# A change to a kernel

A Trainium2 kernel in raw Bass. Each change is traced through the code before it is run; then its result is given, and at the end why.

## The inputs

The reference program's inputs, by name, type and shape:

~~~text
L0_attn_a_x: float32 [8, 1024, 128]
L0_attn_a_Wqkv: float32 [384, 128]
L0_attn_a_bqkv: float32 [384]
L0_attn_a_gq: float32 [128]
L0_attn_a_gk: float32 [128]
L0_attn_a_Wout: float32 [128, 128]
L0_attn_a_bout: float32 [128]
L0_attn_a_gout: float32 [128]
L0_attn_b_time_decay: float32 [128]
L0_attn_b_time_first: float32 [128]
L0_attn_b_time_mix_k: float32 [1, 1, 128]
L0_attn_b_time_mix_v: float32 [1, 1, 128]
L0_attn_b_time_mix_r: float32 [1, 1, 128]
L0_attn_b_Wk: float32 [128, 128]
L0_attn_b_Wv: float32 [128, 128]
L0_attn_b_Wr: float32 [128, 128]
L0_attn_b_Wo: float32 [128, 128]
L0_ffn_Wr: float32 [8, 128]
L0_ffn_br: float32 [8]
L0_ffn_Wl1: float32 [8, 128, 512]
L0_ffn_bl1: float32 [8, 512]
L0_ffn_Wl2: float32 [8, 256, 128]
L0_ffn_bl2: float32 [8, 128]
L0_ffn_biases_N: float32 [8]
~~~

## The kernel

This version passes the check below. Parts that the changes do not touch are left out, as marked.

~~~python
from contextlib import ExitStack
import concourse.bass as bass
from concourse import mybir
F32 = mybir.dt.float32
F32R = mybir.dt.float32r
BF16 = mybir.dt.bfloat16
I32 = mybir.dt.int32
U32 = mybir.dt.uint32
ALU = mybir.AluOpType
ACT = mybir.ActivationFunctionType
AX = mybir.AxisListType
P = 128
BATCH, SEQ, D = 8, 1024, 128
TOKENS = BATCH * SEQ
TPC = 4
CHUNK = TPC * P
HALVES = SEQ // CHUNK
# ... lines 18 to 20 left out
NE, TOPK, HID = 8, 2, 256
HCH = HID // P
ROW_W = D + 2
NO_RESULT = TOKENS * TOPK
# ... lines 25 to 33 stand in the diff
LN_EPS, RMS_EPS, LIN_EPS = 1e-5, 1.1920929e-07, 1e-6
NO_PAST = -1e38
B_QKV, B_OUT = 0, 3 * D
B_ALL = B_OUT + D
K_ID, K_TRI, K_BLOCK = 0, P, 2 * P
# ... lines 39 to 46 left out
def program(nc, x, cosine, sine, consts, w_qkv, w_out, g_qk, g_qk_swapped, g_out, bias_cols, w_router,
            router_rows, w_up, w_down, up_bias, down_bias, channel, w_k, w_v, w_r, w_o, out):
    with ExitStack() as ctx:
        def sb(name, shape, dt=F32):
            return ctx.enter_context(nc.sbuf_tensor(name, shape, dt))
        def sem(name):
            return ctx.enter_context(nc.semaphore(name))
        def sem2(name):
            return [sem(f"{name}{c}") for c in range(HALVES)]
        def dram(name, shape, dt=F32):
            return nc.dram_tensor(name, shape, dt).ap()
# ... lines 58 to 64 stand in the diff
        wout_sb = sb("wout_sb", [P, D])
        wrouter_sb = sb("wrouter_sb", [P, NE])
# ... lines 67 to 73 stand in the diff
        gout_sb = sb("gout_sb", [P, D])
        rope_c = sb("rope_c", [P, SEQ // P, 2 * D])
        rope_s = sb("rope_s", [P, SEQ // P, 2 * D])
# ... lines 77 to 94 left out
        ident = k_sb[:, K_ID:K_ID + P]
# ... lines 96 to 112 left out
        rstd2 = halves("rstd2_", [P, TPC])
        hffn_t = halves("hffn_t", [P, CHUNK])
# ... lines 115 to 121 stand in the diff
        kf, onorm = ([a[:, 1 + c * CHUNK:1 + (c + 1) * CHUNK].rearrange("p (j d) -> p j d", d=D) for c in range(HALVES)]
                     for a in (num, den))
# ... lines 124 to 160 left out
        ntile_i = sb("ntile_i", [P, NE], I32)
# ... lines 162 to 166 left out
        tail_i = sb("tail_i", [P, NE], I32)
        last_row = sb("last_row", [P, 1])
        expert_all = sb("expert_all", [P, LOADED])
# ... lines 170 to 178 stand in the diff
        final_out = xsum + xmid
        hseq = sb("hseq", [P, 1 + SEQ])
        top = sb("top", [P, 1 + SEQ])
# ... lines 182 to 185 left out
        rwkv = squares[:].rearrange("p a j n -> p (a j n)")
        hmix_t = halves("hmix_t", [P, CHUNK])
# ... lines 188 to 200 stand in the diff
                      for a in (hseq, top, num, den) for i in range(HALVES)])
        final_y = back_x + [expo[:, i, :].rearrange("p (m d) -> p m d", d=D) for i in range(2)]
        banks = ctx.enter_context(nc.psum_tensor("banks", [P, 8, CHUNK], F32))
        bank = [banks[:, i, :] for i in range(8)]
        tiles4 = lambda a: a.rearrange("p (j n) -> p j n", j=TPC)
        ps_half = [bank[0], bank[1]]
        ps_small = bank[2]
        ps_vk = bank[3]
        ps_turn = [bank[4], bank[5]]
        ps_qkv = [bank[6], bank[7]]
        ps_den = [ps_turn[c][:, 0:TPC * HEADS].rearrange("p (j h) -> p j h", j=TPC) for c in range(HALVES)]
# ... lines 212 to 219 stand in the diff
        ps_k, ps_v = pair(4), pair(6)
        consts_in, weights_in, rope_in, experts_in = sem("consts_in"), sem("weights_in"), sem("rope_in"), sem("experts_in")
        bias_in, split_out, rows_in, rows_zero = sem("bias_in"), sem("split_out"), sem("rows_in"), sem("rows_zero")
        dve_step, act_step, place_step = sem("dve_step"), sem("act_step"), sem("place_step")
        setup_done, split_done = sem("setup_done"), sem("split_done")
# ... lines 225 to 227 left out
        qkv_done, qkv_taken, qkdev_ready, qkrstd_ready, rotated_ready = (
            sem("qkv_done"), sem("qkv_taken"), sem2("qkdev_ready"), sem2("qkrstd_ready"), sem2("rotated_ready"))
        kf_ready, qf_ready, qf_turned, qft_ready = sem2("kf_ready"), sem2("qf_ready"), sem2("qf_turned"), sem2("qft_ready")
        vk_ready, state_ready, res_ready = sem("vk_ready"), sem("state_ready"), sem("res_ready")
# ... lines 232 to 236 left out
        score_ready, member_ready, rank_ready = sem("score_ready"), sem("member_ready"), sem("rank_ready")
        place_ready = sem("place_ready")
        queued = sem2("queued")
# ... lines 240 to 252 stand in the diff
        k_ready, v_ready, r_ready = sem("k_ready"), sem("v_ready"), sem("r_ready")
        past_expo, past_ex, now_expo, gap_ready, now_ex, er_ready = (
            sem("past_expo"), sem("past_ex"), sem("now_expo"), sem("gap_ready"), sem("now_ex"), sem("er_ready"))
        ev_ready = sem("ev_ready")
        xold_copied = sem2("xold_copied")
        rwkv_ready, mixed_ready = sem2("rwkv_ready"), sem2("mixed_ready")
        final_in, out_stored = ([sem(f"{name}{i}") for i in range(RING)] for name in ("final_in", "out_stored"))
        final_x_in = sem("final_x_in")
        final_weighted, final_first, final_ready = sem("final_weighted"), sem("final_first"), sem("final_ready")
        block = ctx.enter_context(nc.Block())
# ... lines 263 to 287 stand in the diff
            for c in range(HALVES):
                sp.dma_start(xin[c][:], rows(x, c)).then_inc(x_loaded[c], 16)
            for group, loaded in ((FIRST_USED, consts_in), (ROPE, rope_in), (WEIGHTS, weights_in)):
                for dst, src in group:
                    sp.dma_start(dst, src).then_inc(loaded, 16)
            for c in range(HALVES):
                sp.dma_start(xold[c][:], rows(x, c)).then_inc(xold_loaded[c], 16)
            for dst, src in EXPERTS:
                sp.dma_start(dst, src).then_inc(experts_in, 16)
            def load_results(chunk, dst, loaded):
                rows_of = result_dram[bass.ds(chunk * (CHUNK * TOPK), CHUNK * TOPK), :]
                sp.dma_start(dst.rearrange("p (j k) d -> p j k d", k=TOPK),
                             rows_of.rearrange("(j p k) d -> p j k d", p=P, k=TOPK)).then_inc(loaded, 16)
            def store(c, m, dst, row):
                sp.wait_ge(xres_ready[c], m)
                sp.dma_start(rows(dst, row * HALVES + c), xres[c][:]).then_inc(x_stored[c], 16)
            def tails(f):
                sp.wait_ge(tail_ready, f + 1)
                for e in range(NE):
                    row = sp.value_load(tail_i[0:1, e:e + 1], min_val=0, max_val=NE * REGION - XROWS)
                    sp.dma_start(queue_dram[bass.ds(row, XROWS), :].rearrange("(h p) w -> p h w", p=P),
                                 tail_rows[:, None, :].to_broadcast([P, XPARTS, ROW_W])).then_inc(tails_queued, 16)
            def experts(f):
                tails(f)
                for c in range(HALVES):
                    sp.wait_ge(queued[c], 16 + SCATTERS * BATCH * (f + 1))
                sp.wait_ge(tails_queued, 16 * NE * (f + 1))
                sp.wait_ge(table_ready, f + 1)
# ... lines 316 to 330 stand in the diff
            def next_residual(m):
                for c in range(HALVES):
                    store(c, m, x1_dram, m - 1)
                    sp.dma_start(xold[c][:], rows(x, m * HALVES + c)).then_inc(xold_loaded[c], 16)
            for c in range(HALVES):
                sp.wait_ge(h_ready[c], 1)
                sp.dma_start(xin[c][:], rows(x, HALVES + c)).then_inc(x_loaded[c], 16)
            with sp.Fori(1, BATCH - 1) as m:
                for c in range(HALVES):
                    sp.wait_ge(h_ready[c], m + 1)
                    sp.dma_start(xin[c][:], rows(x, m * HALVES + (HALVES + c))).then_inc(x_loaded[c], 16)
                next_residual(m)
            next_residual(BATCH - 1)
            for c in range(HALVES):
                store(c, BATCH, x1_dram, BATCH - 1)
                sp.wait_ge(x_stored[c], 16 * (BATCH + 1))
                sp.dma_start(xin[c][:], rows(x1_dram, c)).then_inc(x_loaded[c], 16)
            experts(FIRST)
            def load_sums(m):
                for c in range(HALVES):
                    sp.wait_ge(xsum_ready[c], m)
                    sp.dma_start(xin[c][:], rows(x1_dram, m * HALVES + c)).then_inc(x_loaded[c], 16)
                    load_results(m * HALVES + c, back_x[c], results_in[c])
            load_sums(1)
            with sp.Fori(BATCH + 1, 2 * BATCH - 1) as m:
# ... lines 356 to 358 left out
            for c in range(HALVES):
                store(c, 2 * BATCH - 1, x3_dram, BATCH - 2)
# ... lines 361 to 367 stand in the diff
            def load_final(i, chunk):
                load_results(chunk, final_y[i], final_in[i])
            def store_final(i, chunk):
                sp.dma_start(rows(out, chunk), final_out[i][:]).then_inc(out_stored[i], 16)
            for i in range(RING):
                load_final(i, i)
            with sp.Fori(1, CHUNKS // RING) as n:
                for i in range(RING):
                    sp.wait_ge(final_ready, n * RING + (i + 1 - RING))
                    load_final(i, n * RING + i)
                    store_final(i, n * RING + (i - RING))
            for i in range(RING):
                sp.wait_ge(final_ready, CHUNKS - RING + i + 1)
                store_final(i, CHUNKS - RING + i)
            for i in range(RING):
                sp.wait_ge(out_stored[i], 16 * (CHUNKS // RING + 1))
        @block.gpsimd
        def _(pool):
            def scatter(m):
                pool.wait_ge(place_ready, m)
                pool.sem_inc(place_taken, 1)
                for c in range(HALVES):
                    for j in range(TPC):
                        for k in range(TOPK):
                            at = (c * TPC + j) * TOPK + k
                            nc.gpsimd.indirect_dma_start(
# ... lines 394 to 407 stand in the diff
            pool.wait_ge(split_out, 3 * 16)
            pool.wait_ge(rows_zero, 1)
            pool.dma_start(bias_rows[0:3, :], split_dram).then_inc(rows_in, 16)
# ... lines 411 to 420 stand in the diff
            def combine(c, m):
                pool.wait_ge(x_loaded[c], m * 16 + 16 * BATCH)
                pool.wait_ge(weighted[c], m)
                y = back_x[c].rearrange("p (j k) d -> p j k d", k=TOPK)
                nc.gpsimd.tensor_tensor(xsum[c][:], xin[c][:], y[:, :, 0, :], ALU.add).then_inc(first_added[c], 1)
                pool.wait_ge(first_added[c], m)
                nc.gpsimd.tensor_tensor(xsum[c][:], xsum[c][:], y[:, :, 1, :], ALU.add).then_inc(xsum_ready[c], 1)
            def next_sums(m):
                for c in range(HALVES):
                    pool.wait_ge(xold_copied[c], m)
                    pool.wait_ge(h_ready[c], m + BATCH)
                    pool.sem_inc(place_taken, 1)
# ... lines 433 to 443 left out
        def _(act):
# ... lines 445 to 452 left out
            def deviations(c, m, var, moment, dev, ready):
                act.wait_ge(var[c], m)
                nc.scalar.activation(dev[c][:], moment[c][:, :, 1], ACT.Sqrt, bias=ln_eps[:, 0:1]).then_inc(ready[c], 1)
# ... lines 456 to 491 left out
            def attention(done, turned, ahead):
# ... lines 493 to 519 left out
                if done is not None:
                    for c in both:
                        copy_turned(c, done, h2_turned, ps_half[c], hffn_t[c][:], h2t_ready)
                if ahead is not None:
                    for c in both:
                        norms(c, ahead)
            def plan(f):
                if f == FIRST:
                    act.wait_ge(weights_in, 16 * len(WEIGHTS))
                    nc.scalar.activation(exp_decay[:], ch_sb[:, V_DECAY:V_DECAY + 1], ACT.Exp)
                act.wait_ge(gate_in, f + 1)
# ... lines 531 to 562 stand in the diff
                last.then_inc(done, 1)
            def weight(m):
                nc.scalar.activation(gate[:].rearrange("p (j k) -> p j k", k=TOPK),
                                     gate_all[:, bass.ds(m * BT - BT, BT), :], ACT.Copy).then_inc(gate_taken, 1)
                act.wait_ge(gate_taken, m)
                for c in range(HALVES):
                    act.wait_ge(results_in[c], m * 16)
                    weigh(back_x[c], gate[:, c * TPC * TOPK:(c + 1) * TPC * TOPK], weighted[c])
                act.wait_ge(weighted[HALVES - 1], m)
            def weight_final(n):
                nc.scalar.activation(gate4[:].rearrange("p (j k) -> p j k", k=TOPK),
                                     gate_all[:, bass.ds(n * (RING * TPC) - RING * TPC, RING * TPC), :], ACT.Copy).then_inc(gate_taken, 1)
# ... lines 575 to 579 left out
            def way_in(m):
# ... lines 581 to 584 left out
                for c in range(HALVES):
                    act.wait_ge(h_turned[c], m)
                    nc.scalar.activation(hseq[:, 1 + c * CHUNK:1 + (c + 1) * CHUNK], ps_turn3, ACT.Copy).then_inc(ht_ready[c], 1)
            def keep_sums(m, before):
                for c in range(HALVES):
                    act.wait_ge(xsum_ready[c], m)
                    if before is not None:
                        act.wait_ge(mixed_ready[c], before)
                    nc.scalar.activation(xmid[c][:], xsum[c][:], ACT.Copy).then_inc(xold_copied[c], 1)
            def exponentials(m):
                act.wait_ge(past_expo, m)
                nc.scalar.activation(expo[:, 2:4, :], expo[:, 2:4, :], ACT.Exp).then_inc(past_ex, 1)
                act.wait_ge(now_expo, m)
                nc.scalar.activation(expo[:, 0, :], gap, ACT.Relu)
                nc.scalar.activation(expo[:, 1, :], gap, ACT.Relu, scale=-1.0).then_inc(gap_ready, 1)
# ... lines 600 to 648 left out
        def _(pe):
# ... lines 650 to 653 left out
            def bias(dst, column, width, stop):
# ... lines 655 to 706 left out
            def attention(done, turned, ahead):
# ... lines 708 to 712 left out
                if done is not None:
                    for c in both:
                        pe.wait_ge(attn_ready[c], done)
# ... lines 716 to 723 left out
                if ahead is not None:
                    for c in both:
                        pe.wait_ge(h_ready[c], ahead)
# ... lines 727 to 730 left out
                if done is not None:
                    for c in both:
                        turn_for_router(c, done)
                    scores(done)
                if turned is not None:
                    read_state(turned)
                if done is not None:
                    ranks(done)
            def plan(f):
# ... lines 740 to 784 stand in the diff
                    if c:
                        pe.wait_ge(ht_ready[0], m)
                    turn(ps_turn3, hmix[c]).then_inc(h_turned[c], 1)
            def project(dst, i, halves=range(HALVES)):
                for c in halves:
                    part = dst[:, c * CHUNK:(c + 1) * CHUNK]
                    nc.tensor.matmul(part, wnow_sb[:, i, :], hseq[:, 1 + c * CHUNK:1 + (c + 1) * CHUNK], start=True, stop=False)
                    last = nc.tensor.matmul(part, wpast_sb[:, i, :], hseq[:, c * CHUNK:(c + 1) * CHUNK], start=False, stop=True)
# ... lines 793 to 797 left out
            def mixing(m, ahead):
# ... lines 799 to 806 left out
                for c in both:
                    pe.wait_ge(rwkv_ready[c], m - BATCH)
                    for j in range(TPC):
                        tile = slice(c * CHUNK + j * P, c * CHUNK + (j + 1) * P)
                        done = nc.tensor.matmul(tiles4(ps_half[c])[:, j, :], rwkv[:, tile], wo_sb[:], start=False, stop=(j == TPC - 1))
                    done.then_inc(mixed_ready[c], 1)
# ... lines 813 to 847 left out
        def _(dve):
# ... lines 849 to 910 left out
            def choose(m, f):
                at = m * BT - (1 + f * BATCH) * BT
# ... lines 913 to 933 left out
            def place(m):
# ... lines 935 to 939 left out
                nc.vector.tensor_tensor(picked[:], onehot[:], place8[:, :, None, :].to_broadcast([P, BT, TOPK, NE]), ALU.mult).then_inc(place_step, 1)
                dve.wait_ge(place_step, m * PLACE_STEPS - 1)
                nc.vector.tensor_reduce(place_f[:], picked[:], AX.X, ALU.add).then_inc(place_step, 1)
                dve.wait_ge(place_step, m * PLACE_STEPS)
                nc.vector.tensor_copy(place_i[:], place_f[:].rearrange("p j k -> p (j k)")).then_inc(place_ready, 1)
            def plan(f):
# ... lines 946 to 967 left out
                settle(nc.vector.tensor_tensor(row_g, row_f, tile_at[0:1], ALU.add))
                nc.vector.tensor_scalar(tile_row[:], row_g, last_row[0:1, :], None, ALU.min).then_inc(table_ready, 1)
                settle(nc.vector.tensor_reduce(top_all[:], score_all[:], AX.X, ALU.max))
                nc.vector.tensor_tensor(small_a, score_all[:], top_all[:, :, None].to_broadcast([P, TILES, NE]), ALU.subtract).then_inc(gate_in, 1)
                dve.wait_ge(gate_exp, f + 1)
                if f == FIRST:
                    nc.vector.tensor_scalar(w_sb[:], exp_decay[:], -1.0, None, ALU.mult)
                settle(nc.vector.tensor_tensor(big, onehot_all[:], small_a[:, :, None, :].to_broadcast([P, TILES, TOPK, NE]), ALU.mult))
                settle(nc.vector.tensor_reduce(gate_w[:], big, AX.X, ALU.add))
# ... lines 977 to 1033 stand in the diff
                    nc.vector.reciprocal(qk_rstd[c][:], qk_dev[c][:]).then_inc(qkrstd_ready[c], 1)
            def rotate(c, m):
                dve.wait_ge(qkv_taken, m * BT + ((c + 1) * TPC - BT))
                at = slice(c * TPC, (c + 1) * TPC)
                nc.vector.tensor_tensor(rotated[c][:], qkv[c][:, :, 0:2 * D], rope_c[:, at, :], ALU.mult)
                pairs = lambda a: a.rearrange("p j (m r) -> p j m r", r=2)
                a, s, o = pairs(qkv[c][:, :, 0:2 * D]), pairs(rope_s[:, at, :]), pairs(rope2[:])
                for r in range(2):
                    last = nc.vector.tensor_tensor(o[:, :, :, r], a[:, :, :, 1 - r], s[:, :, :, r], ALU.mult)
                settle(last)
                nc.vector.tensor_tensor(rotated[c][:], rotated[c][:], rope2[:], ALU.add).then_inc(rotated_ready[c], 1)
                dve.wait_ge(rotated_ready[c], m)
            def divide(m):
# ... lines 1047 to 1052 left out
                for c in both:
                    need(settled[c])
                    nc.vector.tensor_tensor(heads(attn[c][:]), heads(tiles4(ps_half[c])),
                                            rden[c][:, :, :, None].to_broadcast([P, TPC, HEADS, DH]), ALU.mult).then_inc(attn_ready[c], 1)
            def residual(m):
# ... lines 1058 to 1065 left out
                for c in both:
# ... lines 1067 to 1069 left out
                    nc.vector.tensor_tensor(xres[c][:], onorm[c][:], xold[c][:], ALU.add).then_inc(xres_ready[c], 1)
# ... lines 1071 to 1102 left out
            before, after = slice(0, SEQ), slice(1, 1 + SEQ)
# ... lines 1104 to 1125 left out
            def outputs(row, num_done, den_done):
# ... lines 1127 to 1136 left out
                for c in both:
                    part = slice(c * CHUNK, (c + 1) * CHUNK)
# ... lines 1139 to 1175 left out
            for half in range(2):
                cols = slice(half * D, (half + 1) * D)
# ... lines 1178 to 1183 left out
            for i in range(3):
                nc.vector.tensor_scalar(wnow_sb[:, i, :], wkvr_sb[:, i, :], ch_sb[:, V_MIXK + i:V_MIXK + i + 1], None, ALU.mult)
                nc.vector.tensor_scalar(wpast_sb[:, i, :], wkvr_sb[:, i, :], mix_left[:, i:i + 1], None, ALU.mult)
# ... lines 1187 to 1192 left out
            for c in range(HALVES):
# ... lines 1194 to 1199 stand in the diff
            with dve.Fori(1, BATCH - 1) as m:
                attention(m, m + 1, m + 2)
            attention(BATCH - 1, BATCH, None)
            attention(BATCH, None, None)
            plan(FIRST)
            experts(FIRST)
# ... lines 1206 to 1219 left out
            for chunk in range(CHUNKS):
# ... lines 1221 to 1230 left out
                nc.vector.tensor_tensor(final_out[i][:], final_out[i][:], y[:, :, 1, :], ALU.add).then_inc(final_ready, 1)
def kernel(**inputs):
# ... lines 1233 to 1240 left out
    at = lambda name: a["L0_attn_a_" + name]
# ... lines 1242 to 1250 left out
    part, feature = np.arange(P), np.arange(D)
# ... lines 1252 to 1285 left out
~~~

## The check

Each version is built for the chip and then run in the instruction-level simulator with its race detector on. The run must end, and the outputs must be finite and agree with the reference within bounds. A version can fail by a data race, a semaphore race, a deadlock, NaN or inf, wrong values, a read of memory that it has not written, or a refusal by the build. The simulator fills memory that was never written with NaN and refuses most reads of bytes that still belong to an earlier tile.

## Change 1, to the kernel above

~~~diff
--- before.py
+++ after.py
@@ -25,9 +25,13 @@
 XPARTS = 2
 XROWS = XPARTS * P
 REGION = TOKENS + XROWS
-STEP = 8
+STEP = 12
 XTILES = -(-(TOKENS * TOPK // XROWS + NE - 1) // STEP) * STEP
-LOADED = XTILES + STEP
+SLOTS = 6
+LOADED = XTILES
+ROUNDS = XTILES // STEP
+WSLOTS = 4
+UPS = 3
 RES_W = D + HEADS
 BT = HALVES * TPC
 RING = 4
@@ -58,7 +62,7 @@
         x1_dram = dram("x1_dram", [TOKENS, D])
         x3_dram = dram("x3_dram", [TOKENS, D])
         queue_dram = dram("queue_dram", [NE * REGION, ROW_W])
-        result_dram = dram("result_dram", [NO_RESULT + P + STEP, D])
+        result_dram = dram("result_dram", [NO_RESULT + P + SLOTS, D])
         split_dram = dram("split_dram", [3, B_ALL], BF16)
         k_sb = sb("k_sb", [P, K_ALL])
         wqkv_sb = sb("wqkv_sb", [P, 3 * D])
@@ -67,7 +71,6 @@
         up_bias_sb = sb("up_bias_sb", [P, NE * 2 * HCH])
         down_bias_sb = sb("down_bias_sb", [P, NE * D])
         rows_sb = sb("rows_sb", [P, 2 * NE])
-        up_hi = sb("up_hi", [P, NE * 2 * HID], F32R)
         wdown_sb = sb("wdown_sb", [P, NE * HCH * D])
         gqk_sb = sb("gqk_sb", [P, 2 * D])
         gqks_sb = sb("gqks_sb", [P, 2 * D])
@@ -115,7 +118,7 @@
         qkv = halves("qkv", [P, TPC, 3 * D + 1])
         with nc.sbuf_tensor("rotated0", [P, TPC, 2 * D], F32) as rotated0, nc.sbuf_tensor("rotated1", [P, TPC, 2 * D], F32) as rotated1:
             rotated = [rotated0, rotated1]
-        tile_up = [sb(f"tile_up{i}", [P, 2, 2 * HID], F32R) for i in range(2)]
+        tile_up = [sb(f"tile_up{i}", [P, 2 * HID]) for i in range(WSLOTS)]
         rope2 = sb("rope2", [P, TPC, 2 * D])
         num = sb("num", [P, 1 + SEQ])
         den = sb("den", [P, 1 + SEQ])
@@ -170,9 +173,9 @@
         row_f, row_g = (out_squares[:].rearrange("p j n -> p (j n)")[0:1, i * LOADED:(i + 1) * LOADED] for i in range(2))
         tile_row = sb("tile_row", [1, LOADED], I32)
         tile_expert = sb("tile_expert", [1, LOADED], I32)
-        xtile = [sb(f"xtile{i}", [P, XPARTS, ROW_W]) for i in range(STEP)]
-        result_row = [sb(f"result_row{i}", [P, XPARTS], I32) for i in range(STEP)]
-        ytile = [sb(f"ytile{i}", [P, XPARTS, D]) for i in range(STEP)]
+        xtile = [sb(f"xtile{i}", [P, XPARTS, ROW_W]) for i in range(SLOTS)]
+        result_row = [sb(f"result_row{i}", [P, XPARTS], I32) for i in range(SLOTS)]
+        ytile = [sb(f"ytile{i}", [P, XPARTS, D]) for i in range(SLOTS)]
         back_x = [qkv[c][:].rearrange("p j n -> p (j n)")[:, 0:TPC * TOPK * D].rearrange("p (m d) -> p m d", d=D) for c in range(HALVES)]
         gate = sb("gate", [P, BT * TOPK])
         gate4 = sb("gate4", [P, RING * TPC * TOPK])
@@ -188,13 +191,10 @@
         qf, attn = halves("qf", [P, TPC, D]), halves("attn", [P, TPC, D])
         qf_t, attn_t = halves("qf_t", [P, CHUNK]), halves("attn_t", [P, CHUNK])
         pair2 = lambda name, shape, dt: [sb(f"{name}{i}", shape, dt) for i in range(2)]
-        xt_parts = pair2("xt_parts", [P, 2, XROWS], F32R)
-        gated = pair2("gated", [P, HCH, XROWS], F32)
+        xt = pair2("xt", [P, XROWS], F32)
+        gated = [sb(f"gated{i}", [P, HCH, XROWS]) for i in range(UPS)]
         tile_bias = [sb(f"tile_bias{i}", [P, 2 * HCH]) for i in range(STEP)]
-        with nc.sbuf_tensor("expo", [P, 4, SEQ], F32) as expo:
-            pass
-        up_lo = sb("up_lo", [P, NE * 2 * HID], F32R)
-        up_raw = expo[:].rearrange("p a n -> p (a n)")
+        expo = sb("expo", [P, 4, SEQ])
         final_x = ([a.rearrange("p (j d) -> p j d", d=D) for t in (rope_c, rope_s) for a in
                     (t[:].rearrange("p j n -> p (j n)")[:, i * CHUNK:(i + 1) * CHUNK] for i in range(TPC))]
                    + [a[:, 1 + i * CHUNK:1 + (i + 1) * CHUNK].rearrange("p (j d) -> p j d", d=D)
@@ -212,8 +212,8 @@
         ps_score = ps_small[:, 0:BT * NE].rearrange("p (j e) -> p j e", e=NE)
         ps_rank = ps_small[:, 64:64 + BT * NE].rearrange("p (j e) -> p j e", e=NE)
         ps_count = ps_small[:, 128:128 + NE]
-        ps_up = [banks[:, 2 * i:2 * i + 2, :].rearrange("p a (h n) -> p (a h) n", n=XROWS) for i in range(2)]
-        ps_xt, ps_y = ([a[:, 0:XROWS] for a in bank[i:i + 2]] for i in (4, 6))
+        ps_up = [banks[:, 2 * i:2 * i + 2, :].rearrange("p a (h n) -> p (a h) n", n=XROWS) for i in range(UPS)]
+        ps_xt, ps_y = ([bank[b][:, i * XROWS:(i + 1) * XROWS] for i in range(2)] for b in (6, 7))
         pair = lambda i: banks[:, i:i + 2, :].rearrange("p a n -> p (a n)")
         ps_r = pair(0)
         ps_turn3 = bank[3]
@@ -240,13 +240,13 @@
         seen_ready, count_ready, tail_ready, tails_queued = (
             sem("seen_ready"), sem("count_ready"), sem("tail_ready"), sem("tails_queued"))
         table_ready, gate_in, gate_exp = sem("table_ready"), sem("gate_in"), sem("gate_exp")
-        xtile_in = [sem(f"xtile_in{i}") for i in range(STEP)]
-        hi_ready, lo_ready = sem("hi_ready"), sem("lo_ready")
-        xhi_ready, xlo_ready = sem("xhi_ready"), sem("xlo_ready")
+        xtile_in = [sem(f"xtile_in{i}") for i in range(SLOTS)]
+        xt_ready, bias_ready = sem("xt_ready"), sem("bias_ready")
+        tile_up_in = [sem(f"tile_up_in{i}") for i in range(WSLOTS)]
         xtile_turned, up_ready, silu_ready, gated_ready = (
             sem("xtile_turned"), sem("up_ready"), sem("silu_ready"), sem("gated_ready"))
-        wlo_ready, whi_ready, y_ready, ytile_ready = sem("wlo_ready"), sem("whi_ready"), sem("y_ready"), sem("ytile_ready")
-        y_stored = [sem(f"y_stored{i}") for i in range(STEP)]
+        y_ready, ytile_ready = sem("y_ready"), sem("ytile_ready")
+        y_stored = [sem(f"y_stored{i}") for i in range(SLOTS)]
         results_in, place_taken = sem2("results_in"), sem("place_taken")
         gates_ready, gate_taken, weighted, first_added, xsum_ready = (
             sem("gates_ready"), sem("gate_taken"), sem2("weighted"), sem2("first_added"), sem2("xsum_ready"))
@@ -263,25 +263,26 @@
         def rows(dram_ap, chunk):
             return dram_ap[bass.ds(chunk * CHUNK, CHUNK), :].rearrange("(j p) d -> p j d", p=P)
         FIRST, SECOND = 0, 1
-        N_TURN, N_WEIGHTS, N_UP, N_GATE, N_BACK = (XTILES + ahead for ahead in (3, 2, 1, 1, 0))
         PLACE_STEPS = 3
         SCATTERS = 16 * TPC * TOPK
         def read(engine, entries, largest):
             return nc.values_load_multi_w_load_instructions(
                 entries, engines=[engine], min_val=0, max_val=largest,
                 skip_runtime_bounds_check_because="the table's entries are clamped where they are made")[1]
-        def round_of(t, i, before, dmas=1):
-            if isinstance(t, int):
-                return (t // STEP + 1 + before) * (16 * dmas)
-            return (t - i % STEP) * (16 * dmas // STEP) + 16 * dmas * (1 + before)
-        def stored_before(t, i, f):
-            return round_of(t, i, f * (XTILES // STEP) - 1, XPARTS) + 16
+        LAST = ROUNDS - 1
+        GATED_FIRST, YTILE_FIRST = 1, 2
+        def done(f, t):
+            return t + (1 + f * XTILES)
+        def loaded(f, n, slots, at):
+            return n * (16 * (STEP // slots)) + 16 * (f * (XTILES // slots) + at // slots + 1)
+        def stored_before(f, n, at):
+            return n * (16 * XPARTS * (STEP // SLOTS)) + 16 * (XPARTS * (f * (XTILES // SLOTS) + at // SLOTS) + 1)
         FIRST_USED = [(k_sb[:], consts), (wqkv_sb[:], w_qkv)]
         ROPE = [(cos_sb, cosine), (sin_sb, sine), (gqk_sb[:], g_qk), (gqks_sb[:], g_qk_swapped)]
         WEIGHTS = [(wout_sb[:], w_out), (wrouter_sb[:], w_router), (rows_sb[:], router_rows), (up_bias_sb[:], up_bias), (down_bias_sb[:], down_bias), (gout_sb[:], g_out),
                    (ch_sb[:], channel), (wkvr_sb[:, 0, :], w_k), (wkvr_sb[:, 1, :], w_v), (wkvr_sb[:, 2, :], w_r),
                    (wo_sb[:], w_o)]
-        EXPERTS = [(up_raw, w_up), (wdown_sb[:], w_down)]
+        EXPERTS = [(wdown_sb[:], w_down)]
         @block.sync
         def _(sp):
             sp.dma_start(bias_sb[:], bias_cols).then_inc(bias_in, 16)
@@ -316,15 +317,18 @@
                 def load(t, i):
                     row = sp.value_load(tile_row[0:1, bass.ds(t, 1)], min_val=0, max_val=NE * REGION - XROWS)
                     sp.dma_start(xtile[i][:], queue_dram[bass.ds(row, XROWS), :].rearrange("(h p) w -> p h w", p=P)).then_inc(xtile_in[i], 16)
-                for t in range(STEP):
+                for t in range(SLOTS):
                     load(t, t)
-                with sp.Fori(0, XTILES // STEP) as n:
+                def reload(n, i):
+                    sp.wait_ge(gated_ready, done(f, n * STEP + i) + GATED_FIRST)
+                    load(n * STEP + (i + SLOTS), i % SLOTS)
+                with sp.Fori(0, LAST) as n:
                     for i in range(STEP):
-                        sp.wait_ge(gated_ready, n * STEP + (i + 1 + f * N_GATE))
-                        load(n * STEP + (i + STEP), i)
-                for i in range(STEP):
-                    sp.wait_ge(xtile_in[i], 16 * (LOADED // STEP) * (f + 1))
-                    sp.wait_ge(y_stored[i], 16 * (XPARTS * (XTILES // STEP) * (f + 1) + 1))
+                        reload(n, i)
+                for i in range(STEP - SLOTS):
+                    reload(LAST, i)
+                for i in range(SLOTS):
+                    sp.wait_ge(y_stored[i], 16 * (XPARTS * (XTILES // SLOTS) * (f + 1) + 1))
                 if f == FIRST:
                     for c in range(HALVES):
                         load_results(c, back_x[c], results_in[c])
@@ -361,7 +365,6 @@
             for c in range(HALVES):
                 store(c, 2 * BATCH, x3_dram, BATCH - 1)
                 sp.wait_ge(x_stored[c], 16 * (2 * BATCH + 1))
-            sp.dma_start(up_raw, w_up).then_inc(experts_in, 16)
             for chunk in range(CHUNKS):
                 sp.dma_start(final_x[chunk], rows(x3_dram, chunk)).then_inc(final_x_in, 16)
             experts(SECOND)
@@ -394,14 +397,14 @@
                                 queue_dram, bass.IndirectOffsetOnAxis(ap=place_i[:, at:at + 1], axis=0),
                                 hffn[c][:, j, :], None).then_inc(queued[c], 16)
             def experts(f):
-                with pool.Fori(0, XTILES // STEP) as n:
+                with pool.Fori(0, ROUNDS) as n:
                     for i in range(STEP):
-                        pool.wait_ge(ytile_ready, n * STEP + (i + 1 + f * N_BACK))
+                        pool.wait_ge(ytile_ready, done(f, n * STEP + i) + YTILE_FIRST)
                         pool.sem_inc(place_taken, 1)
                         for h in range(XPARTS):
                             nc.gpsimd.indirect_dma_start(
-                                result_dram, bass.IndirectOffsetOnAxis(ap=result_row[i][:, h:h + 1], axis=0),
-                                ytile[i][:, h, :], None, bounds_check=NO_RESULT - 1, oob_is_err=False).then_inc(y_stored[i], 16)
+                                result_dram, bass.IndirectOffsetOnAxis(ap=result_row[i % SLOTS][:, h:h + 1], axis=0),
+                                ytile[i % SLOTS][:, h, :], None, bounds_check=NO_RESULT - 1, oob_is_err=False).then_inc(y_stored[i % SLOTS], 16)
             pool.wait_ge(split_done, 1)
             for i in range(3):
                 pool.dma_start(split_dram[i, :].rearrange("(p n) -> p n", p=P), bias_parts[:, i, :]).then_inc(split_out, 16)
@@ -411,10 +414,8 @@
             pool.wait_ge(setup_done, 1)
             for c in range(HALVES):
                 pool.dma_start(queue_dram[bass.ds((c + 1) * REGION - 1, 1), :], tail_rows[0:1, :]).then_inc(queued[c], 16)
-            for i in range(STEP):
+            for i in range(SLOTS):
                 pool.dma_start(result_dram[bass.ds(NO_RESULT + P + i, 1), :], tail_rows[0:1, 0:D]).then_inc(y_stored[i], 16)
-            pool.wait_ge(experts_in, 16 * len(EXPERTS))
-            nc.gpsimd.tensor_copy(up_hi[:], up_raw).then_inc(hi_ready, 1)
             with pool.Fori(1, BATCH + 1) as m:
                 scatter(m)
             experts(FIRST)
@@ -531,32 +532,39 @@
                 nc.scalar.activation(small_a, small_a, ACT.Exp).then_inc(gate_exp, 1)
             def experts(f):
                 def silu_up(t, i):
-                    act.wait_ge(up_ready, t + (2 + f * N_UP))
-                    at = (i + 1) % 2
+                    act.wait_ge(bias_ready, done(f, t))
+                    act.wait_ge(up_ready, done(f, t))
                     for h in range(HCH):
-                        last = nc.scalar.activation(gated[at][:, h, :], ps_up[at][:, h, :], ACT.Silu, bias=tile_bias[(i + 1) % STEP][:, h:h + 1])
+                        last = nc.scalar.activation(gated[i % UPS][:, h, :], ps_up[i % UPS][:, h, :], ACT.Silu, bias=tile_bias[i % STEP][:, h:h + 1])
                     last.then_inc(silu_ready, 1)
-                def split_x(t, i):
-                    act.wait_ge(xtile_turned, t + (4 + f * N_TURN))
-                    nc.scalar.activation(xt_parts[(i + 3) % 2][:, 0, :], ps_xt[(i + 3) % 2], ACT.Copy).then_inc(xhi_ready, 1)
-                def weights(t, i, e):
-                    nc.scalar.activation(tile_up[i % 2][:, 0, :], up_hi[:, bass.ds(e * (2 * HID), 2 * HID)].bitcast(F32), ACT.Copy).then_inc(whi_ready, 1)
+                def empty_x(t, i):
+                    act.wait_ge(xtile_turned, done(f, t))
+                    nc.scalar.activation(xt[i % 2][:], ps_xt[i % 2], ACT.Copy).then_inc(xt_ready, 1)
+                def weights(i, e):
+                    nc.scalar.dma_start(tile_up[i % WSLOTS][:], w_up[:, bass.ds(e * (2 * HID), 2 * HID)]).then_inc(tile_up_in[i % WSLOTS], 16)
+                def steps(n, left):
+                    first = n * STEP
+                    e = read(mybir.EngineType.Activation, tile_expert[0:1, bass.ds(first + 2 + WSLOTS, min(STEP, left - 2 - WSLOTS))], NE - 1)
+                    for i in range(STEP):
+                        if i + 2 < left:
+                            silu_up(first + i + 2, i + 2)
+                        if i + 2 + WSLOTS < left:
+                            weights(i + 2 + WSLOTS, e[i])
+                        if i + 4 < left:
+                            empty_x(first + i + 4, i + 4)
                 act.wait_ge(table_ready, f + 1)
-                act.wait_ge(lo_ready, f + 1)
-                e = read(mybir.EngineType.Activation, tile_expert[0:1, 0:2], NE - 1)
-                for t in range(-3, 0):
-                    if t + 2 >= 0:
-                        weights(t, t, e[t + 2])
-                    if t + 1 >= 0:
-                        silu_up(t, t)
-                    split_x(t, t)
-                with act.Fori(0, XTILES // STEP) as n:
-                    first = n * STEP
-                    e = read(mybir.EngineType.Activation, tile_expert[0:1, bass.ds(first + 2, STEP)], NE - 1)
-                    for i in range(STEP):
-                        weights(first + i, i, e[i])
-                        silu_up(first + i, i)
-                        split_x(first + i, i)
+                e = read(mybir.EngineType.Activation, tile_expert[0:1, 0:2 + WSLOTS], NE - 1)
+                for t in range(WSLOTS):
+                    weights(t, e[t])
+                empty_x(0, 0)
+                empty_x(1, 1)
+                for t in range(2):
+                    silu_up(t, t)
+                    weights(t + WSLOTS, e[t + WSLOTS])
+                    empty_x(t + 2, t + 2)
+                with act.Fori(0, LAST) as n:
+                    steps(n, 2 * STEP)
+                steps(LAST, STEP)
             def weigh(y, g, done, first=0, step=1):
                 for at in range(first, TPC * TOPK, step):
                     last = nc.scalar.activation(y[:, at, :], y[:, at, :], ACT.Copy, scale=g[:, at:at + 1])
@@ -740,45 +748,49 @@
                 pe.wait_ge(seen_ready, (f + 1) * BATCH)
                 nc.tensor.matmul(ps_count, ones_bf[:], seen[:], start=True, stop=True).then_inc(count_ready, 1)
             def experts(f):
-                def up(t, i):
-                    pe.wait_ge(xlo_ready, t + (2 + f * N_TURN))
-                    pe.wait_ge(whi_ready, t + (2 + f * N_WEIGHTS))
-                    pe.wait_ge(wlo_ready, t + (2 + f * N_WEIGHTS))
-                    at = (i + 1) % 2
+                def up(n, i):
+                    t = n * STEP + i
+                    pe.wait_ge(xt_ready, done(f, t))
+                    pe.wait_ge(tile_up_in[i % WSLOTS], loaded(f, n, WSLOTS, i))
+                    if not (isinstance(t, int) and t < UPS):
+                        pe.wait_ge(gated_ready, done(f, t - UPS) + GATED_FIRST)
                     for h in range(2 * HCH):
-                        cols = slice(h * P, (h + 1) * P)
-                        hi, lo = (tile_up[at][:, part, cols] for part in range(2))
-                        nc.tensor.matmul(ps_up[at][:, h, :], hi, xt_parts[at][:, 0, :], start=True, stop=False)
-                        nc.tensor.matmul(ps_up[at][:, h, :], hi, xt_parts[at][:, 1, :], start=False, stop=False)
-                        last = nc.tensor.matmul(ps_up[at][:, h, :], lo, xt_parts[at][:, 0, :], start=False, stop=True)
+                        last = nc.tensor.matmul(ps_up[i % UPS][:, h, :], tile_up[i % WSLOTS][:, h * P:(h + 1) * P], xt[i % 2][:],
+                                                start=True, stop=True)
                     last.then_inc(up_ready, 1)
-                def turn_x(t, i):
-                    slot = (i + 3) % STEP
-                    pe.wait_ge(xtile_in[slot], round_of(t + 3, i + 3, f * (LOADED // STEP)))
+                def turn_x(n, i):
+                    pe.wait_ge(xtile_in[i % SLOTS], loaded(f, n, SLOTS, i))
                     for part in range(XPARTS):
-                        last = nc.tensor.transpose(ps_xt[(i + 3) % 2][:, part * P:(part + 1) * P], xtile[slot][:, part, 0:D], ident)
+                        last = nc.tensor.transpose(ps_xt[i % 2][:, part * P:(part + 1) * P], xtile[i % SLOTS][:, part, 0:D], ident)
                     last.then_inc(xtile_turned, 1)
-                def down(t, i, e):
-                    pe.wait_ge(gated_ready, t + (1 + f * N_GATE))
+                def down(n, i, e):
+                    t = n * STEP + i
+                    pe.wait_ge(gated_ready, done(f, t) + GATED_FIRST)
+                    pe.wait_ge(ytile_ready, done(f, t - 2) + YTILE_FIRST)
                     for part in range(XPARTS):
                         tokens = slice(part * P, (part + 1) * P)
                         y = ps_y[i % 2][:, part * D:(part + 1) * D]
                         for h in range(HCH):
-                            last = nc.tensor.matmul(y, gated[i % 2][:, h, tokens], wdown_sb[:, bass.ds(e * (HCH * D) + h * D, D)],
+                            last = nc.tensor.matmul(y, gated[i % UPS][:, h, tokens], wdown_sb[:, bass.ds(e * (HCH * D) + h * D, D)],
                                                     start=(h == 0), stop=(h == HCH - 1))
                     last.then_inc(y_ready, 1)
+                def steps(n, left):
+                    e = read(mybir.EngineType.PE, tile_expert[0:1, bass.ds(n * STEP, STEP)], NE - 1)
+                    for i in range(STEP):
+                        if i + 2 < left:
+                            up(n, i + 2)
+                        if i + 4 < left:
+                            turn_x(n, i + 4)
+                        down(n, i, e[i])
                 pe.wait_ge(table_ready, f + 1)
-                for t in range(-3, 0):
-                    if t + 1 >= 0:
-                        up(t, t)
-                    turn_x(t, t)
-                with pe.Fori(0, XTILES // STEP) as n:
-                    first = n * STEP
-                    e = read(mybir.EngineType.PE, tile_expert[0:1, bass.ds(first, STEP)], NE - 1)
-                    for i in range(STEP):
-                        up(first + i, i)
-                        down(first + i, i, e[i])
-                        turn_x(first + i, i)
+                turn_x(0, 0)
+                turn_x(0, 1)
+                for t in range(2):
+                    up(0, t)
+                    turn_x(0, t + 2)
+                with pe.Fori(0, LAST) as n:
+                    steps(n, 2 * STEP)
+                steps(LAST, STEP)
             def turn_in(m):
                 for c in range(HALVES):
                     pe.wait_ge(h_ready[c], m)
@@ -977,57 +989,47 @@
                 settle(nc.vector.tensor_tensor(gate_sum[:], gate_w[:, :, 0], gate_w[:, :, 1], ALU.add))
                 settle(nc.vector.reciprocal(gate_sum[:], gate_sum[:]))
                 nc.vector.tensor_tensor(gate_all[:], gate_w[:], gate_sum[:, :, None].to_broadcast([P, TILES, TOPK]), ALU.mult).then_inc(gates_ready, 1)
-                if f == FIRST:
-                    dve.wait_ge(hi_ready, 1)
-                else:
-                    dve.wait_ge(experts_in, 16 * (len(EXPERTS) + 1))
-                nc.vector.tensor_tensor(up_lo[:], up_raw, up_hi[:].bitcast(F32), ALU.subtract).then_inc(lo_ready, 1)
             def experts(f):
-                def place_rows(t, i):
-                    slot = (i + 2) % STEP
-                    dve.wait_ge(xtile_in[slot], round_of(t + 2, i + 2, f * (LOADED // STEP)))
-                    dve.wait_ge(y_stored[slot], stored_before(t + 2, i + 2, f))
-                    nc.vector.scalar_tensor_tensor(result_row[slot][:], xtile[slot][:, :, D + 1], expert_all[:, bass.ds(t + 2, 1)],
+                def place_rows(n, i):
+                    slot = i % SLOTS
+                    dve.wait_ge(xtile_in[slot], loaded(f, n, SLOTS, i))
+                    dve.wait_ge(y_stored[slot], stored_before(f, n, i))
+                    nc.vector.scalar_tensor_tensor(result_row[slot][:], xtile[slot][:, :, D + 1], expert_all[:, bass.ds(n * STEP + i, 1)],
                                                    xtile[slot][:, :, D], ALU.is_equal, ALU.add)
-                def gate(t, i):
-                    dve.wait_ge(silu_ready, t + (2 + f * N_UP))
-                    at = (i + 1) % 2
+                def take_bias(i, e):
+                    nc.vector.tensor_copy(tile_bias[i % STEP][:], up_bias_sb[:, bass.ds(e * (2 * HCH), 2 * HCH)]).then_inc(bias_ready, 1)
+                def gate(n, i):
+                    dve.wait_ge(silu_ready, done(f, n * STEP + i))
                     for h in range(HCH):
-                        last = nc.vector.scalar_tensor_tensor(gated[at][:, h, :], ps_up[at][:, HCH + h, :],
-                                                              tile_bias[(i + 1) % STEP][:, HCH + h:HCH + h + 1], gated[at][:, h, :], ALU.add, ALU.mult)
+                        last = nc.vector.scalar_tensor_tensor(gated[i % UPS][:, h, :], ps_up[i % UPS][:, HCH + h, :],
+                                                              tile_bias[i % STEP][:, HCH + h:HCH + h + 1], gated[i % UPS][:, h, :], ALU.add, ALU.mult)
                     last.then_inc(gated_ready, 1)
-                def split_x(t, i, e):
-                    nc.vector.tensor_copy(tile_bias[(i + 3) % STEP][:], up_bias_sb[:, bass.ds(e * (2 * HCH), 2 * HCH)])
-                    dve.wait_ge(xhi_ready, t + (4 + f * N_TURN))
-                    at = (i + 3) % 2
-                    nc.vector.tensor_tensor(xt_parts[at][:, 1, :], ps_xt[at], xt_parts[at][:, 0, :].bitcast(F32),
-                                            ALU.subtract).then_inc(xlo_ready, 1)
-                def weights(t, i, e):
-                    nc.vector.tensor_copy(tile_up[i % 2][:, 1, :], up_lo[:, bass.ds(e * (2 * HID), 2 * HID)].bitcast(F32)).then_inc(wlo_ready, 1)
-                def add_bias(t, i, e):
-                    dve.wait_ge(y_ready, t + (1 + f * N_BACK))
-                    dve.wait_ge(y_stored[i], stored_before(t, i, f))
-                    nc.vector.tensor_tensor(ytile[i][:], ps_y[i % 2].rearrange("p (h d) -> p h d", d=D),
+                def add_bias(n, i, e):
+                    dve.wait_ge(y_ready, done(f, n * STEP + i))
+                    dve.wait_ge(y_stored[i % SLOTS], stored_before(f, n, i))
+                    nc.vector.tensor_tensor(ytile[i % SLOTS][:], ps_y[i % 2].rearrange("p (h d) -> p h d", d=D),
                                             down_bias_sb[:, bass.ds(e * D, D)][:, None, :].to_broadcast([P, XPARTS, D]), ALU.add).then_inc(ytile_ready, 1)
+                def steps(n, left):
+                    e = read(mybir.EngineType.DVE, tile_expert[0:1, bass.ds(n * STEP, min(STEP + 4, left))], NE - 1)
+                    for i in range(STEP):
+                        if i + 2 < left:
+                            gate(n, i + 2)
+                        add_bias(n, i, e[i])
+                        if i + 3 < left:
+                            place_rows(n, i + 3)
+                        if i + 4 < left:
+                            take_bias(i + 4, e[i + 4])
                 dve.wait_ge(table_ready, f + 1)
-                dve.wait_ge(lo_ready, f + 1)
-                e = read(mybir.EngineType.DVE, tile_expert[0:1, 0:3], NE - 1)
-                for t in range(-3, 0):
-                    if t + 2 >= 0:
-                        place_rows(t, t)
-                        weights(t, t, e[t + 2])
-                    if t + 1 >= 0:
-                        gate(t, t)
-                    split_x(t, t, e[t + 3])
-                with dve.Fori(0, XTILES // STEP) as n:
-                    first = n * STEP
-                    e = read(mybir.EngineType.DVE, tile_expert[0:1, bass.ds(first, STEP + 3)], NE - 1)
-                    for i in range(STEP):
-                        place_rows(first + i, i)
-                        weights(first + i, i, e[i + 2])
-                        gate(first + i, i)
-                        add_bias(first + i, i, e[i])
-                        split_x(first + i, i, e[i + 3])
+                e = read(mybir.EngineType.DVE, tile_expert[0:1, 0:4], NE - 1)
+                for t in range(4):
+                    take_bias(t, e[t])
+                for t in range(3):
+                    place_rows(0, t)
+                for t in range(2):
+                    gate(0, t)
+                with dve.Fori(0, LAST) as n:
+                    steps(n, 2 * STEP)
+                steps(LAST, STEP)
             def invert_norms(m):
                 for c in both:
                     dve.wait_ge(qkdev_ready[c], m)
@@ -1194,6 +1196,8 @@
                 dve.sem_inc(x_stored[c], 16)
             for i in range(RING):
                 dve.sem_inc(out_stored[i], 16)
+            dve.sem_inc(gated_ready, GATED_FIRST)
+            dve.sem_inc(ytile_ready, YTILE_FIRST)
             begin()
             attention(None, 1, 2)
             begin()
~~~

### Trace

1. Hunks in order.
- Constants: `STEP` 8→12, `SLOTS=6`, `LOADED=XTILES`, `ROUNDS`, `WSLOTS=4`, `UPS=3`.
- `result_dram` has `SLOTS` spare rows. `up_hi` goes. `tile_up` becomes four F32 tiles of 2 KiB. xtile, result_row and ytile drop to 6 slots.
- `xt` replaces `xt_parts`, `gated` has 3 buffers, `expo` is a plain tensor, and `up_lo` and `up_raw` go.
- PSUM: `ps_up` takes banks 0-5. `ps_xt` takes both halves of bank 6, `ps_y` both halves of bank 7.
- Semaphores: the hi/lo ones go; `xt_ready`, `bias_ready`, `tile_up_in` come. The helpers become `done`, `loaded`, `stored_before`. `EXPERTS` keeps only `wdown_sb`.
- SP: new reload loops; the final `xtile_in` waits and the second `w_up` load go.
- Pool: new slots; the `experts_in` wait and the `up_hi` copy go.
- ACT: weight DMAs, `empty_x`, a peeled last round. PE: plain F32 matmuls. DVE: `take_bias`, reordered steps, loss of the `hi_ready`/`experts_in` waits, initial `sem_inc`s.

2. Counts. 16384/256 + 7 = 71, rounded to 72 tiles, so `ROUNDS` = 6 and `LAST` = 5. 12 divides by 6, 4, 3 and 2, so static slot choices agree with the tile number. `LOADED` was 80 (72+8) and is now 72. The largest table index used is 71: SP's last reload is `60 + 5 + 6` = 71; ACT's last read is entries 66..71; DVE's last non-final read is 48..63, and the final one is 60..71. No index passes the end.

3. Space. `up_hi` and `up_lo` were 8·512·4 = 16384 bytes each. `up_lo` reused the space of `expo`, which now stays allocated at 16384. Six fewer slots across three arrays and a smaller `xt` outweigh the third `gated` (2 KiB) and four more small biases. `tile_up` is 4·2048 = 8192, as before, over the freed `rotated0/1` (2·4096). Space shrinks.

4. Does a weight DMA land on live `rotated` data or an unread weight? ACT passes `table_ready` first, which DVE increments in `plan` after its attention work. Inside the loop `weights(i + 6)` follows `silu_up(i + 2)`, whose `up_ready` wait proves `up(i+2)` has read that slot. PE's wait for tile 14 (n=1, at=2) is 48+16 = 64, four DMAs into slot 2 (tiles 2, 6, 10, 14). Correct.

5. xtile reload. Tile t+6 loads after `gated_ready >= t+2`, with an initial 1 in the count, hence after gate(t). DVE issues `place_rows(t)` before gate(t), and PE's `turn_x(t)` precedes up(t). For tile 71, `reload(LAST, 5)` waits on gate(65). All 72 tiles are loaded once. In phase 1 the base is 72, and `loaded` adds 12 per slot; consistent.

6. Result slots. `stored_before` for tile 6 is 16·(2·1+1) = 48: the initial 16 plus two scatters for tile 0. At n=1, at=14 it is 64 + 16·5 = 144, which is tile 26: (26//6)·32+16 = 144. This guards both `result_row` and `ytile` reuse.

7. `gated` and `ps_up`. The first looped up, t=2, waits for 2−3+1+1 = 1, met by `dve.sem_inc(gated_ready, GATED_FIRST)`. Tile 3 waits for 2, gate(0) done. `silu_up(3)` writes gated[0] after up(3), which PE issues after down(0); matmuls start and complete in order by the Trainium skill's TensorE page. In phase 1 tile 2 waits for 73, the total of phase 0. Closed.

8. `xt`: `empty_x(t)` follows the `up_ready` wait for t−2, and `turn_x(t)` follows up(t−2), which waited for `xt_ready`. The same bytes are ordered.

9. Deadlock? Step i on PE: up(i+2) needs ACT's `empty_x(i+2)` from step i−2 and gate(i−1) from DVE step i−3. turn_x(i+4) needs a load gated on gate(i−2). down(i) needs gate(i) and add_bias(i−2). DVE gate(i+2) needs silu(i+2), whose bias was taken at step i−2. All edges point backwards. In the last round the guards 10, 8, 9 and 6 match producers and consumers. No cycle.

10. Who now orders the `wdown_sb` load before its reader? It arrives by `sp.dma_start(dst, src).then_inc(experts_in, 16)`. Formerly Pool's `pool.wait_ge(experts_in, 16 * len(EXPERTS))` led to `hi_ready`, DVE's `lo_ready`, ACT's weights and `whi_ready`, and so to PE before `down`. Every link of that chain is removed. The new PE `plan` waits on `seen_ready`. `experts` waits on `table_ready`, `xt_ready`, `tile_up_in`, `gated_ready`, `xtile_in` and `ytile_ready`, none of them derived from `experts_in`. `down` then reads `wdown_sb[:, bass.ds(...)]`. The Trainium skill's DMA page says completion is not FIFO per issuing engine, and only the full increment shows landing. Lines 813 to 847, PE's main body, are left out and could hold a direct wait; the old chain did not need one. On the printed lines PE has no wait on `experts_in` before the read.

11. Bank 6. PE's `turn_x(t+1)` writes one half while ACT's `empty_x(t)` may read the other. Before `turn_x(4)`, PE has waited for `xt_ready` only up to tile 2, and for `gated_ready` 1. `empty_x(3)` is released as soon as `turn_x(3)` ends and is not waited for. Formerly these were banks 4 and 5. The PSUM page of the Trainium skill says a TensorE write beside a ScalarE read in one bank and quadrant collides even at disjoint columns.

12. Bank 7. `down(t)` waits for ytile t−2 only: t−2+1+2, with the initial 2. DVE's `add_bias(t-1)` may still read the other half of bank 7. It comes after gate(t+1), so gate(t) does not order it either. A second bank overlap of the same kind.

13. Legality. F32 by F32 matmul, 256 columns, with ACT and DVE evacuation, is ordinary. `w_up[:, bass.ds(e*512, 512)]` is 2 KiB per partition within the 4096 columns that `up_raw` took. Nothing refuses it.

14. Weighing. Slot arithmetic, prologues and the last round hold. One kind of missing order remains: concurrent two-engine access to banks 6 and 7. Data would probably be right in time, so a race report is the expected first failure, not wrong values. The forecast is a data race.

Verdict before the run: it fails with a data race (chance of passing: 24 in 100).

### Result

The version failed with a data race.

~~~text
PsumBankConflict: PSUM bank conflict (core 0): PE WRITE(banks) and the earlier Activation READ(banks) both use PSUM bank 6, partitions 0-31, and nothing orders them: the earlier instruction is Activation instruction #519 and engine PE is only synchronized with Activation instructions through #512.
Prior Instruction I-2411 : ACT Activation wait:S[xtile_turned]>=1 out=[dt.float32@xt0_set:[[256, 128], [1, 256]]] in=[dt.float32@banks_set+3072:[[4096, 128], [1, 256]], 0, 1, 0] func=ActivationFunctionType.Copy  update:S[xt_ready]++1
Current Instruction I-3854 :  PE Matmult wait:S[xtile_in1]>=16 out=[dt.float32@banks_set+3328:[[4096, 128], [1, 128]]] in=[dt.float32@k_sb_set:[[553, 128], [1, 128]], dt.float32@xtile1_set:[[260, 128], [1, 128]]] start_tensor_calc=True stop_tensor_calc=True is_transpose=True tile_size=(128, 128) tile_position=(0, 0) 
~~~

## Trying a fix

Step 11 found this: Activation #519, `empty_x(0)`, reads +3072 in bank 6; PE, ordered through #512, writes +3328 in `turn_x(0, 1)`. `turn_x` must await the preceding `xt_ready`. Step 12 names the companion, mended by a later `ytile_ready`; for step 10's doubt an `experts_in` wait is added.

~~~diff
--- before.py
+++ after.py
@@ -761,4 +761,6 @@
                 def turn_x(n, i):
                     pe.wait_ge(xtile_in[i % SLOTS], loaded(f, n, SLOTS, i))
+                    if i:
+                        pe.wait_ge(xt_ready, done(f, n * STEP + i - 1))
                     for part in range(XPARTS):
                         last = nc.tensor.transpose(ps_xt[i % 2][:, part * P:(part + 1) * P], xtile[i % SLOTS][:, part, 0:D], ident)
@@ -767,5 +769,5 @@
                     t = n * STEP + i
                     pe.wait_ge(gated_ready, done(f, t) + GATED_FIRST)
-                    pe.wait_ge(ytile_ready, done(f, t - 2) + YTILE_FIRST)
+                    pe.wait_ge(ytile_ready, done(f, t - 1) + YTILE_FIRST)
                     for part in range(XPARTS):
                         tokens = slice(part * P, (part + 1) * P)
@@ -784,4 +786,5 @@
                         down(n, i, e[i])
                 pe.wait_ge(table_ready, f + 1)
+                pe.wait_ge(experts_in, 16 * len(EXPERTS))
                 turn_x(0, 0)
                 turn_x(0, 1)
~~~

Each transpose now follows the previous bank 6 read, and each `down` follows the previous bank 7 read. Tile 0 of `down` waits for 2, the initial increment. The added edges point to earlier steps: `empty_x(i + 3)` and `add_bias(i - 1)` need only `up(i + 1)` and older work, so no cycle appears. `experts_in` reaches exactly 16. The remaining risk is an order at a phase boundary that rests on left-out lines. Chance of passing: 82 in 100.

The patched version passed the check.

The run confirms that no race is reported with the three edits together; the patched version was not run on a chip. The patch cures the bank 6 fault and gives up overlap of neighbouring tiles in banks 6 and 7. Neither the bank 7 wait nor the `experts_in` wait was tested alone. The forecast's "need only `up(i + 1)` and older work" is false: `turn_x(i + 3)` and `down(i - 1)` follow `up(i + 1)`, in step i−1.

## Why change 1 failed

The Trainium skill's PSUM page sets the rule by bank and quadrant, so disjoint columns do not separate a TensorE write from a ScalarE read. Before the change `ps_xt` had banks 4 and 5, and each `up` waited for `xlo_ready` before the transpose that reused its bank. If the two accesses overlap in time on a chip, `PSUM_COLLISION` is raised, and colliding reads mostly return wrong data. The change was not run on a chip.

The trace in hindsight. The forecast was right. Step 11 decided it, naming bank 6, PE's transpose and ACT's `empty_x`. Its example, `turn_x(4)` against `empty_x(3)`, is a real gap; the reported pair comes earlier, in the prologue. The numbers recounted in steps 2 to 9 hold.

Step 12's bank 7 gap holds on the printed lines: `down(t)` leaves `add_bias(t-1)` unordered. The patched version closes it, but no run names that pair.

The message does not bear on step 10's doubt on `wdown_sb`. The patched version adds an `experts_in` wait on PE, so its pass does not show whether the read was ordered without it. Step 14's "Data would probably be right in time" does not carry over to a chip's bank collisions.

To carry over. When double buffers that had a PSUM bank each are packed as two column halves of one bank, on the same quadrants, check that the other engine's access to the neighbouring half is ordered too, beginning with the first two prologue calls; a wait for the tile two back no longer suffices.
